# A change to a kernel

A Trainium2 kernel in raw Bass. Each change is traced through the code before it is run; then its result is given, and at the end why.

## The inputs

From the reference program:

~~~python
kernel_name = 'mk_macaron_d2_jaxref_r4_5e682b'
~~~

The reference program's inputs, by name, type and shape:

~~~text
L0_attn_x: float32 [2, 1024, 512]
L0_attn_Wq: float32 [512, 512]
L0_attn_bq: float32 [512]
L0_attn_Wk: float32 [128, 512]
L0_attn_bk: float32 [128]
L0_attn_Wv: float32 [128, 512]
L0_attn_bv: float32 [128]
L0_attn_Wo: float32 [512, 512]
L0_attn_bo: float32 [512]
L0_ffn_gate_w: float32 [512, 1536]
L0_ffn_up_w: float32 [512, 1536]
L0_ffn_down_w: float32 [1536, 512]
L0_ffn_gate_scale: float32 [1536]
L0_ffn_up_scale: float32 [1536]
L0_ffn_down_scale: float32 [512]
L1_attn_w_attn: float32 [512, 1536]
L1_attn_w_proj: float32 [512, 512]
L1_ffn_w_gate: float32 [2048, 512]
L1_ffn_w_up: float32 [2048, 512]
L1_ffn_w_down: float32 [512, 2048]
~~~

## The kernel

This version passes the check below. Parts that the changes do not touch are left out, as marked.

~~~python
from collections import defaultdict
from contextlib import ExitStack
import numpy as np
import concourse.bass as bass
from concourse import mybir
F32 = mybir.dt.float32
F32R = mybir.dt.float32r
F16 = mybir.dt.float16
BF16 = mybir.dt.bfloat16
FP8 = mybir.dt.float8e4
ALU = mybir.AluOpType
ACT = mybir.ActivationFunctionType
AX = mybir.AxisListType
P = 128
BATCH, SEQ, D = 2, 1024, 512
TOK = BATCH * SEQ
NT = TOK // P
ST = SEQ // P
KT = D // P
CH = 512
NC = TOK // CH
CT = CH // P
# ... lines 23 to 25 left out
VW = HD + 1
HALF = P // 2
EPS = 1e-5
MASKED = -1e30
FP8_TRN_MAX = 240.0
NAN_SCALE = 3.4e38 / 464.0
P_SCALE_LN = float(np.log(1024.0))
HI, LO = 0, 1
THREE = ((HI, HI), (HI, LO), (LO, HI))
STAGES = ("f0", "a0", "f0", "f1", "a1", "f1")
HIDDEN = {"f0": 1536, "f1": 2048}
WIDE = {"f0": 384, "f1": 256}
GROUPS = {n: HIDDEN[n] // WIDE[n] for n in HIDDEN}
MTS = {n: WIDE[n] // P for n in WIDE}
# ... lines 40 to 47 stand in the diff
def names_of_group(s, g):
    return "qk" if g == 0 or STAGES[s] == "a1" else "q"
class Beside:
    def __init__(self, plan):
        self.plan, self.waiting, self.running, self.every, self.ticks = plan, [], [], 1, 0
    def tick(self, start=True):
        for job in list(self.running):
            self.advance(job)
        self.ticks += 1
        if start and self.waiting and self.ticks % self.every == 0:
            self.start(self.waiting.pop(0))
    def start(self, job):
        self.running.append(job)
        self.advance(job)
    def advance(self, job):
        self.plan += job.pop(0)
# ... lines 64 to 66 left out
        return any(j is job for j in self.waiting + self.running)
# ... lines 68 to 73 left out
def make_plan():
    plan = []
# ... lines 76 to 99 left out
    def ffn(s):
        kind = STAGES[s]
        groups, mts = GROUPS[kind], MTS[kind]
        plan.append(("begin", s))
        weights.waiting += ffn_weights(s, 0, ("down",))
        pending = None
        def down(g, c):
            for i in range(CT):
                plan.append(("down", s, g, c, i))
                tick()
        for g in range(groups):
            for c in range(NC):
# ... lines 112 to 118 left out
                if c == 1 and g + 1 < groups:
                    weights.waiting += ffn_weights(s, g + 1, ("gate", "up", "down"))
# ... lines 121 to 125 left out
                for m in range(mts):
                    plan.append(("gu", s, g, c, m))
                    if m > 0:
                        plan.append(("a_lo", s, g, c, m - 1))
                        tick()
                plan.append(("a_lo", s, g, c, mts - 1))
                tick()
                if pending:
                    down(*pending)
                pending = (g, c)
        down(*pending)
# ... lines 137 to 139 left out
    def attention(s):
        grouped = STAGES[s] == "a0"
        norms.flush()
        plan.append(("begin", s))
        plan.append(("v_ones", s))
# ... lines 145 to 147 left out
        for b in range(BATCH):
            first, clears = Beside(plan), Beside(plan)
# ... lines 150 to 154 left out
            first.waiting += group_jobs(0)
            while first.waiting or first.running:
                first.tick()
# ... lines 158 to 161 left out
            for j in range(HPG):
                for n in "qk":
                    plan.append(("stack", s, b, n, 0, j))
            def row_unit(u):
                n, i = divmod(u, ST)
                if n < HEADS:
                    plan.append(("row", s, b, n, (u - AHEAD) % ST))
                    if i == ST - 1:
                        side.start([[], [("m_tp", s, b, n)], [("m_lo", s, b, n)]])
            if grouped:
                for t in range(ST):
                    plan.append(("bias_x", s, b, t))
            side = Beside(plan)
            if grouped:
                side.waiting += [[[("v_chunk", s, b, c)], [("v_turn", s, b, c)],
                                  [("v_out", s, b, c)]] for c in range(2)]
            else:
                side.waiting += [[[("v_tile", s, b, t)], [("v_out", s, b, t)]]
                                 for t in range(ST)]
            tiles, wait = len(side.waiting), 2
            for u in range(-wait, AHEAD):
                side.tick(start=(u + wait) * tiles // (AHEAD + wait)
                          != (u + wait - 1) * tiles // (AHEAD + wait))
                if u >= 0:
                    row_unit(u)
            side.flush()
            units = HPG * ST
            beside = {}
            last = (HPG - 1) * units
            behind = []
# ... lines 192 to 199 stand in the diff
                if at == 0 and g + 1 < HPG:
                    beside.update({u + 2 * k: job for k, job in enumerate(group_jobs(g + 1))})
                if at == 20 and g + 2 < HPG:
                    beside.update({u + 2 * k: job for k, job in
                                   enumerate(group_weights(s, b, g + 2))})
                if u == last + 2:
                    jobs = [split(s, "o", b, k) for k in range(KT)]
                    if b + 1 < BATCH:
                        jobs += group_weights(s, b + 1, 0) + group_weights(s, b + 1, 1)
                    else:
                        jobs += first_weights(s + 1)
                    step = (units - 4) // len(jobs)
                    beside.update({u + step * k: job for k, job in enumerate(jobs)})
                side.tick(start=False)
# ... lines 214 to 221 stand in the diff
                if g + 1 < HPG:
                    for j, when in enumerate((17, 18, 24, 31)):
                        if at == when:
                            for m in ("q" if grouped else "qk"):
                                plan.append(("stack", s, b, m, g + 1, j))
            for unit in behind:
                times_v(*unit)
            side.flush()
            if b + 1 < BATCH:
                beside_o.waiting += [split(s, "v", b + 1, k) for k in range(v_pieces)]
# ... lines 232 to 237 left out
            for t in range(ST):
# ... lines 239 to 242 left out
                plan.append(("oproj", s, b, t))
# ... lines 244 to 254 left out
    for s in range(len(STAGES)):
        (ffn if is_ffn(s) else attention)(s)
    return plan
RAISED = {
    "ln_stats": ("ln_bn", "ln_mv", "ln_ve", "ln_rs"), "ln_norm": ("ln_nm",),
    "ln_tp": ("ln_tp", "ln_hi"), "ln_lo": ("ln_lo",),
    "w_split": ("w_hi", "w_lo"), "q8": ("q_one", "q_half"),
    "q_a": ("q_low", "q_clp", "q_over"), "q_b": ("q_sum", "q_zero", "q_out"),
    "gu": ("gate", "up", "silu", "prod", "a_hi"), "a_lo": ("a_lo",),
    "clear": ("q_clear", "k_clear", "k_put"), "v_ones": ("v_ones",),
# ... lines 265 to 271 stand in the diff
def raised(step):
    kind = step[0]
    if kind == "down":
        return ("down", "dso", "x_pool") if STAGES[step[1]] == "f0" else ("down", "x_add")
    if kind == "piece_out":
        return ("rope", "qk_hi", "qk_lo") if STAGES[step[1]] == "a0" else ("qk_hi", "qk_lo")
    return RAISED.get(kind, ())
class Order:
    def __init__(self, plan):
        counts, kinds = defaultdict(int), defaultdict(int)
        self.value, self.place, self.names = {}, {}, set()
        for step in plan:
            for name in raised(step):
                counts[name] += 1
                self.value[name, step] = counts[name]
                self.names.add(name)
            self.place[step] = kinds[step[0]]
            kinds[step[0]] += 1
    def at(self, name, *step):
        return self.value[name, step]
    def nth(self, *step):
        return self.place[step]
def bank_turns(plan):
    banks, earlier, used = {}, {}, {}
    slots, accs, acc_at = list(range(6)), [6, 7], 0
    for step in plan:
        kind = step[0]
        width = 0
        if kind in ("gu",) or kind == "row" and (step[4] + 1) * P > CH:
            width = 2
        elif kind in ("ln_tp", "piece", "v_tile", "v_chunk", "v_turn", "row", "m_tp", "key",
                      "y_turn", "y_tp") or kind == "down" and step[4] >= 2:
            width = 1
        if width:
            age = {bank: n for n, bank in enumerate(slots)}
            first = min(range(6 - width + 1),
                        key=lambda i: max(age[j] for j in range(i, i + width)))
            mine = list(range(first, first + width))
            for bank in mine:
                slots.remove(bank)
                slots.append(bank)
        elif kind in ("down", "oproj") or kind == "pv" and step[4] == 0:
# ... lines 314 to 324 left out
def strip_turns(plan, size):
    place, before, at = {}, {}, defaultdict(int)
    held = defaultdict(list)
    for step in plan:
        if step[0] != "key" or step[5] > 0:
            continue
        unit = step[1:5]
        key = step[1:3]
        width = SEQ - unit[3] * P
        begin = at[key] if at[key] + width <= size else 0
        at[key] = end = begin + width
        place[unit] = (begin, end)
        over = [u for u, lo, hi in held[key] if lo < end and hi > begin]
        before[unit] = over[-1] if over else None
        held[key] = [(u, lo, hi) for u, lo, hi in held[key] if not (lo < end and hi > begin)]
        held[key].append((unit, begin, end))
# ... lines 341 to 344 left out
    def wait_ge(self, sem, value):
        if self.met.get(sem.name, 0) < value:
            self.met[sem.name] = value
            self.engine.wait_ge(sem, value)
def build(nc, a, out):
    plan = make_plan()
    order = Order(plan)
    at, nth = order.at, order.nth
    banks, bank_earlier = bank_turns(plan)
    e32_place, e32_before = strip_turns(plan, E32)
    with ExitStack() as ctx:
        def sbuf(scope, name, shape, dt=F32):
            return scope.enter_context(nc.sbuf_tensor(name, shape, dt))
        sem = {n: ctx.enter_context(nc.semaphore(n)) for n in sorted(order.names)}
        const = ctx.enter_context(nc.semaphore("const"))
        x_in = [ctx.enter_context(nc.semaphore(f"x_in{t}")) for t in range(NT)]
        raw_in = [ctx.enter_context(nc.semaphore(f"raw_in{i}")) for i in range(2)]
        stacked = {n: [ctx.enter_context(nc.semaphore(f"{n}_st{j}")) for j in range(HPG)]
                   for n in "qk"}
        m_in = [ctx.enter_context(nc.semaphore(f"m_in{i}")) for i in range(2)]
        scales_in = ctx.enter_context(nc.semaphore("scales_in"))
        bias_in = ctx.enter_context(nc.semaphore("bias_in"))
        stored = ctx.enter_context(nc.semaphore("stored"))
        x = sbuf(ctx, "x", [P, NT, D])
        hA = [sbuf(ctx, f"hA_{p}", [P, KT, SEQ], F32R) for p in ("hi", "lo")]
        wmem = sbuf(ctx, "wmem", [P, 2, 4, D], F32R)
# ... lines 371 to 379 stand in the diff
        minus_half = sbuf(ctx, "minus_half", [P, 1])
        p_scale = sbuf(ctx, "p_scale", [P, 1])
        def rounding_set(scope, tag):
            return ([sbuf(scope, f"{tag}q8{k}", [P, D], FP8) for k in range(2)],
                    [sbuf(scope, f"{tag}qb{k}", [P, D], BF16) for k in range(3)],
                    sbuf(scope, f"{tag}qz", [P, D]))
        psum = ctx.enter_context(nc.psum_tensor("psum", [P, 8, 512], F32))
        wflat = wmem[:].rearrange("p a b d -> p (a b d)")
        T = {}
        for s, kind in enumerate(STAGES):
            t = T[s] = {}
            with ExitStack() as sc:
                tag = f"s{s}{kind}"
                if is_ffn(s):
                    wn, parts, mts = KT * WIDE[kind], PARTS[kind], MTS[kind]
                    t["hB"] = [sbuf(sc, f"{tag}hB{p}", [P, KT, SEQ], F32R) for p in range(2)]
# ... lines 396 to 409 left out
                else:
# ... lines 411 to 413 left out
                    t["kst"] = sbuf(sc, f"{tag}kst", [P, HPG, SEQ], F32R)
                    t["qst"] = sbuf(sc, f"{tag}qst", [P, HPG, SEQ], F32R)
                    t["stage"] = {n: [sbuf(sc, f"{tag}{n}s{p}", [P, SEQ], F32R)
                                      for p in range(2)] for n in "qk"}
                    t["o_w"] = [[t["stage"]["qk"[k // 2]][p][:, k % 2 * D:(k % 2 + 1) * D]
                                 for k in range(KT)] for p in range(2)]
                    t["y"] = sbuf(sc, f"{tag}y", [P, ST, D])
                    t["rden"] = [sbuf(sc, f"{tag}rden{i}", [P, CT, 2]) for i in range(2)]
                    t["negmax"] = [sbuf(sc, f"{tag}negmax{i}", [P, ST]) for i in range(2)]
                    t["mrow"] = [[sbuf(sc, f"{tag}mrow{i}{p}", [ST, P], F32R) for p in range(2)]
                                 for i in range(2)]
                    if kind == "a0":
                        t["q_sets"] = [rounding_set(sc, tag)]
                        t["rope"] = {n: sbuf(sc, f"{tag}rope{n}", [P, SEQ]) for n in "qk"}
# ... lines 428 to 440 stand in the diff
                            if b + 1 < BATCH:
                                t["vw"].append([sbuf(part, f"{tag}vw{b + 1}{p}", [P, vp, D], F32R)
                                                for p in range(2)])
                            t["yT"].append([[sbuf(part, f"{tag}yT{b}{i}{p}", [P, KT, 2, P], F32R)
                                             for p in range(2)] for i in range(2)])
        def h_chunk(s, c):
            if is_ffn(s):
                return [q[:, :, c % 2 * CH:(c % 2 + 1) * CH] for q in (hA, T[s]["hB"])[c // 2]]
            return [q[:, :, c % 2 * CH:(c % 2 + 1) * CH] for q in hA]
        def last_piece(s, b, g, i):
# ... lines 451 to 462 left out
        def x_done(s, t):
# ... lines 464 to 467 left out
            if kind == "f0":
                return sem["x_pool"], at("x_pool", "down", s, GROUPS[kind] - 1, c, i)
            if kind == "f1":
                return sem["x_add"], at("x_add", "down", s, GROUPS[kind] - 1, c, i)
            return sem["x_add"], at("x_add", "oproj", s, t // ST, t % ST)
        def x_before(s, g, t):
# ... lines 474 to 476 left out
            return sem[name], at(name, "down", s, g - 1, t // CT, t % CT)
# ... lines 478 to 482 left out
        def w_place(s, name, g, i):
            if is_ffn(s):
                n = ("gate", "up", "down").index(name)
# ... lines 486 to 488 left out
            if name == "v":
                return [q[:, i, :] for q in T[s]["vw"][g]]
            return [T[s]["o_w"][p][i] for p in range(2)]
        def w_read(s, name, g, i):
            p = s - 1
            if is_ffn(s):
                if g >= 2:
                    return [(sem["down"], at("down", "down", s, g - 2, NC - 1, CT - 1))]
                if g == 1 or name == "down":
# ... lines 498 to 500 left out
                if is_ffn(p):
                    return [(sem["down"], at("down", "down", p, GROUPS[STAGES[p]] - 2, NC - 1,
                                             CT - 1))]
                return [(sem["proj"], at("proj", *last_piece(p, 1, HPG - 1, 3)))]
            if name in "qk":
# ... lines 506 to 510 left out
                return [(sem["down"], at("down", "down", p, GROUPS[STAGES[p]] - 2, NC - 1,
                                         CT - 1))]
            if name == "v":
                return [(sem["pv"], at("pv", "pv", s, 0, HEADS - 1, ST - 1))] if g else \
# ... lines 515 to 528 left out
        for step in plan:
# ... lines 530 to 540 left out
        for step in plan:
            if step[0] == "q8":
                s, name, g, _ = piece = step[1:]
                early = s > 0 and g == 0 and name != "down"
# ... lines 545 to 555 left out
        def raw_of(step):
            k = nth("w_in", *step)
            return raw[k % 2], raw_in[k % 2], 16 * (k // 2 + 1)
        def read_by(step, k):
            kind = step[0]
            if kind == "pv":
                return sem["y_take"], at("y_take", "take", *step[1:4])
# ... lines 563 to 567 left out
            if kind == "y_turn":
                return sem["y_fin"], at("y_fin", "y_fin", *step[1:])
# ... lines 570 to 573 left out
            name = {"gu": "prod", "row": "row_max", "key": "exp", "v_chunk": "v_bias",
                    "y_tp": "y_lo", "oproj": "x_add"}.get(kind)
            if kind == "down":
# ... lines 577 to 590 left out
            return (HPG * j + g, j, j) if STAGES[s] == "a0" else (n, j, n)
        def last_v(s):
            return (2 if STAGES[s] == "a0" else ST) - 1
        def halves(ps, width):
            return ps[:, 0:1, 0:width] if width <= CH else ps[:, :, 0:width // 2]
        def key_cols(jt):
            width = SEQ - jt * P
            cols = max(width, 2 * P)
            pieces = 1 if cols <= CH else 2
            return width, cols, pieces, cols // pieces
# ... lines 601 to 607 stand in the diff
                for before, k in bank_earlier[step]:
                    on.wait_ge(*read_by(before, k))
                first, n = banks[step][0], len(banks[step])
                return psum[:, first:first + n, :]
            def products(out_, terms, done):
                for n, (w, m) in enumerate(terms):
                    ins = pe.matmul(out_, w, m, start=n == 0, stop=n == len(terms) - 1)
                ins.then_inc(done, 1)
            def ln_tp(s, t):
                on.wait_ge(const, CONSTS)
                on.wait_ge(sem["ln_nm"], at("ln_nm", "ln_norm", s, t))
                ps = bank_of(("ln_tp", s, t))
                buf = tmp_of(("ln_norm", s, t))
                for k in range(KT):
                    ins = pe.transpose(ps[:, 0, k * P:(k + 1) * P], buf[:, k * P:(k + 1) * P],
                                       ident[:])
                ins.then_inc(sem["ln_tp"], 1)
            def gu(s, g, c, m):
# ... lines 626 to 628 left out
                ps = bank_of(("gu", s, g, c, m))
                on.wait_ge(sem["ln_lo"], at("ln_lo", "ln_lo", s, c * CT + CT - 1))
                for i, name in enumerate(("gate", "up")):
                    on.wait_ge(*w_ready(s, name, g))
                    views = [q.rearrange("p (k m) -> p k m", k=KT) for q in T[s]["w"][g % 2][i]]
                    products(ps[:, i, :], [(views[wp][:, k, m * P:(m + 1) * P], h[hp][:, k, :])
                                           for k in range(KT) for wp, hp in pairs], sem[name])
            def down(s, g, c, i):
# ... lines 637 to 639 left out
                ps = bank_of(("down", s, g, c, i))
                on.wait_ge(sem["a_lo"], at("a_lo", "a_lo", s, g, c, mts - 1))
                on.wait_ge(*w_ready(s, "down", g))
                wd = [q.rearrange("p (m d) -> p m d", m=mts) for q in T[s]["w"][g % 2][2]]
                act_ = T[s]["a"][(g * NC + c) % 2]
                products(ps[:, 0, :], [(act_[ap][:, m, i * P:(i + 1) * P], wd[wp][:, m, :])
                                       for m in range(mts) for ap, wp in pairs], sem["down"])
            def piece(s, b, n, g, i):
                first = 0 if n == "q" else 2
                cols = slice(i * CH // 2, (i + 1) * CH // 2)
                ps = bank_of(("piece", s, b, n, g, i))
                on.wait_ge(*w_ready(s, n, (b, g)))
                on.wait_ge(sem["ln_lo"], at("ln_lo", "ln_lo", s, (2 * b + i // 2) * CT + CT - 1))
                wv = [wmem[:, g % 2, first + p, :].rearrange("p (k m) -> p k m", k=KT)
                      for p in range(2)]
                products(ps[:, 0, 0:CH // 2], [(wv[wp][:, k, :], hA[hp][:, k, cols])
                                               for k in range(KT) for wp, hp in THREE],
                         sem["proj"])
            def v_tile(s, b, t):
                ps = bank_of(("v_tile", s, b, t))
                on.wait_ge(*w_ready(s, "v", b))
                on.wait_ge(sem["ln_lo"], at("ln_lo", "ln_lo", s, (2 * b + t // CT) * CT + CT - 1))
                vw = T[s]["vw"][b]
                products(ps[:, 0, :], [(hA[hp][:, k, t * P:(t + 1) * P], vw[wp][:, k, :])
                                       for k in range(KT) for wp, hp in THREE], sem["v_mm"])
            def v_chunk(s, b, c):
                ps = bank_of(("v_chunk", s, b, c))
                on.wait_ge(*w_ready(s, "v", b))
                on.wait_ge(sem["ln_lo"], at("ln_lo", "ln_lo", s, (2 * b + c) * CT + CT - 1))
                wv = [q[:, 0, :].rearrange("p (k m) -> p k m", k=KT) for q in T[s]["vw"][b]]
                products(ps[:, 0, :], [(wv[wp][:, k, :], hA[hp][:, k, c * CH:(c + 1) * CH])
                                       for k in range(KT) for wp, hp in THREE], sem["v_mm"])
            def v_turn(s, b, c):
                ps = bank_of(("v_turn", s, b, c))
                buf = tmp_of(("v_chunk", s, b, c))
                on.wait_ge(sem["v_bias"], at("v_bias", "v_chunk", s, b, c))
                for i in range(CT):
                    ins = pe.transpose(ps[:, 0, i * P:(i + 1) * P], buf[:, i * P:(i + 1) * P],
                                       ident[:])
                ins.then_inc(sem["v_tp"], 1)
            def row(s, b, n, i):
                q_st, k_st = T[s]["qst"], T[s]["kst"]
                g, j = divmod(n, HPG)
                width = (i + 1) * P
                cols = max(width, 2 * P)
                pieces = 1 if cols <= CH else 2
                ps = bank_of(("row", s, b, n, i))
                on.wait_ge(*stack_in("stack", s, b, "q", g, j))
# ... lines 688 to 698 stand in the diff
                pe.transpose(ps[0:ST, 0, 0:P], T[s]["negmax"][n % 2][:],
                             ident[:]).then_inc(sem["m_tp"], 1)
            def key(s, b, n, jt, z):
# ... lines 702 to 716 stand in the diff
                begin, end = e32_place[s, b, n, jt]
                e = T[s]["e32"][b][:, begin:end].rearrange("p (t c q) -> p t c q", c=2, q=HALF)
                _, _, pieces, _ = key_cols(jt)
                if jt == 0:
                    bank_of(("pv", s, b, n, jt))
                bank = banks["pv", s, b, n, 0][0]
# ... lines 723 to 728 stand in the diff
                                    stop=jt == ST - 1, skip_group_check=True)
                ins.then_inc(sem["pv"], 1)
            def y_turn(s, b, n):
                ysb = T[s]["ysb"][b][n % 2]
                ps = bank_of(("y_turn", s, b, n))
                on.wait_ge(sem["y_take"], at("y_take", "take", s, b, n))
                for i in range(CT):
                    ins = pe.transpose(ps[:, 0, i * P:i * P + HALF + VW],
                                       ysb[:, i * P:(i + 1) * P],
                                       ident[0:HALF + VW, 0:HALF + VW])
                ins.then_inc(sem["y_turn"], 1)
            def y_tp(s, b, t):
                y = T[s]["y"]
                ps = bank_of(("y_tp", s, b, t))
                on.wait_ge(sem["y_fin"], at("y_fin", "y_fin", s, b, HEADS - 1))
                for k in range(KT):
                    ins = pe.transpose(ps[:, 0, k * P:(k + 1) * P], y[:, t, k * P:(k + 1) * P],
                                       ident[:])
                ins.then_inc(sem["y_tp"], 1)
            def oproj(s, b, t):
                yt, o_w = T[s]["yT"][b][t // 2 % 2], T[s]["o_w"]
                ps = bank_of(("oproj", s, b, t))
                on.wait_ge(sem["y_lo"], at("y_lo", "y_tp", s, b, t // 2 * 2 + 1))
                on.wait_ge(*w_ready(s, "o", b))
                products(ps[:, 0, :], [(yt[yp][:, k, t % 2, :], o_w[wp][k]) for k in range(KT)
                                       for wp, yp in THREE], sem["o_proj"])
            steps = {"ln_tp": ln_tp, "gu": gu, "down": down, "piece": piece, "v_tile": v_tile,
                     "v_chunk": v_chunk, "v_turn": v_turn, "row": row, "m_tp": m_tp, "key": key,
                     "pv": pv, "y_turn": y_turn, "y_tp": y_tp, "oproj": oproj}
# ... lines 758 to 760 left out
        def scalar_program(act):
            on = Waits(act)
            def begin(s):
                if s:
                    on.wait_ge(*x_done(s - 1, NT - 1))
            def ln_tp(s, t):
                c = t // CT
                first, _ = banks["ln_tp", s, t][0], 0
                src = psum[:, first, :].rearrange("p (k q) -> p k q", k=KT)
                cols = slice(t % CT * P, (t % CT + 1) * P)
# ... lines 771 to 773 left out
                act.activation(h_chunk(s, c)[HI][:, :, cols], src,
# ... lines 775 to 781 left out
            def q8_(*piece):
                buf, landed, value = raw_of(piece)
                (one, half), _, _ = q_set_of(piece)
# ... lines 785 to 787 left out
                act.activation(one[:], buf[:], ACT.Copy,
# ... lines 789 to 791 left out
            def gu(s, g, c, m):
                t, k = T[s], nth("gu", s, g, c, m)
# ... lines 794 to 797 left out
                if STAGES[s] == "f0":
                    on.wait_ge(scales_in, 48 * (1 + (s > 0)))
                    mt = g * MTS["f0"] + m
                    act.activation(t["silu"][k % 2][:], psum[:, bank, :], ACT.Silu,
                                   scale=t["gs"][:, mt:mt + 1]).then_inc(sem["silu"], 1)
                else:
                    act.activation(t["silu"][k % 2][:], psum[:, bank, :],
                                   ACT.Silu).then_inc(sem["silu"], 1)
                n = g * NC + c
                if n >= 2:
                    g2, c2 = divmod(n - 2, NC)
                    on.wait_ge(sem["down"], at("down", "down", s, g2, c2, CT - 1))
# ... lines 810 to 818 left out
            def piece_out(s, b, n, g, i):
                cols = slice(i * CH // 2, (i + 1) * CH // 2)
                dst = T[s]["stage"][n][HI][:, cols]
# ... lines 822 to 826 left out
                else:
                    src = psum[:, banks["piece", s, b, n, g, i][0], 0:CH // 2]
# ... lines 829 to 831 left out
            def v_chunk(s, b, c):
                k = tmp_place["v_chunk", s, b, c]
                src = psum[:, banks["v_chunk", s, b, c][0], :]
# ... lines 835 to 839 left out
            def v_out(s, b, t):
                kv = T[s]["kv"]
                tiles = slice(t * CT, (t + 1) * CT) if kv == KV0 else slice(t, t + 1)
                fill, name = (("v_turn", s, b, t), "v_tp") if kv == KV0 else \
                    (("v_tile", s, b, t), "v_mm")
                src = psum[:, banks[fill][0], :].rearrange("p (t h d) -> p t h d", h=kv, d=HD)
                if b:
                    on.wait_ge(sem["pv"], at("pv", "pv", s, b - 1, HEADS - 1, ST - 1))
                on.wait_ge(sem[name], at(name, *fill))
                act.activation(T[s]["v"][:, tiles, :, 0:HD], src,
                               ACT.Copy).then_inc(sem["v_out"], 1)
            def m_tp(s, b, n):
                src = psum[0:ST, banks["m_tp", s, b, n][0], 0:P]
                k = nth("m_tp", s, b, n)
                if k >= 2 and n >= 2:
                    on.wait_ge(m_in[n % 2], 32 * (nth("m_lo", s, b, n) // 2))
                on.wait_ge(sem["m_tp"], at("m_tp", "m_tp", s, b, n))
                act.activation(T[s]["mrow"][n % 2][HI][:], src, ACT.Copy).then_inc(sem["m_hi"], 1)
            def key(s, b, n, jt, z):
                width, cols, pieces, pw = key_cols(jt)
                skip = cols - width
                begin_, _ = e32_place[s, b, n, jt]
                src = psum[:, banks["key", s, b, n, jt, z][0], skip:pw]
                before = e32_before[s, b, n, jt]
                on.wait_ge(const, CONSTS)
                if before:
                    on.wait_ge(sem["pv"], at("pv", "pv", *before))
                on.wait_ge(sem["v_out"], at("v_out", "v_out", s, b, last_v(s)))
                on.wait_ge(sem["s_k"], at("s_k", "key", s, b, n, jt, z))
                act.activation(T[s]["e32"][b][:, begin_ + z * pw:begin_ + (z + 1) * pw - skip],
                               src, ACT.Exp, bias=p_scale[:]).then_inc(sem["exp"], 1)
            def take(s, b, n):
                ysb, bank = T[s]["ysb"][b][n % 2], banks["pv", s, b, n, 0][0]
                if n >= 2:
                    on.wait_ge(sem["y_turn"], at("y_turn", "y_turn", s, b, n - 2))
                elif b:
                    on.wait_ge(sem["y_turn"], at("y_turn", "y_turn", s, b - 1, HEADS - 2 + n))
                on.wait_ge(sem["pv"], at("pv", "pv", s, b, n, ST - 1))
                act.activation(ysb[:], psum[0:HALF + VW, bank, :],
                               ACT.Copy).then_inc(sem["y_take"], 1)
            def y_tp(s, b, t):
                src = psum[:, banks["y_tp", s, b, t][0], :].rearrange(
                    "p (k t q) -> p k t q", k=KT, t=2)
                hi = T[s]["yT"][b][t // 2 % 2][HI]
# ... lines 884 to 888 left out
            steps = {"begin": begin, "ln_tp": ln_tp, "w_split": w_split, "q8": q8_, "gu": gu,
                     "piece_out": piece_out, "v_chunk": v_chunk, "v_out": v_out, "m_tp": m_tp,
                     "key": key, "take": take, "y_tp": y_tp}
# ... lines 892 to 894 left out
        def vector_program(dve):
            on = Waits(dve)
            def begin(s):
# ... lines 898 to 911 left out
            def ln_lo(s, t):
                c = t // CT
                src = psum[:, banks["ln_tp", s, t][0], :].rearrange("p (k q) -> p k q", k=KT)
                cols = slice(t % CT * P, (t % CT + 1) * P)
                hi, lo = [q[:, :, cols] for q in h_chunk(s, c)]
# ... lines 917 to 921 left out
            def q_a(*piece):
                k, m = nth("q_a", *piece), FP8_TRN_MAX
                (one, half), (low, clp, over), _ = q_set_of(piece)
# ... lines 925 to 927 left out
                dve.tensor_scalar(low[:], one[:], m, -m, ALU.min,
# ... lines 929 to 935 left out
            def q_b(*piece):
                k = nth("q_b", *piece)
                _, (low, _, over), zero = q_set_of(piece)
                on.wait_ge(sem["q_low"], k + 1)
                on.wait_ge(sem["q_over"], k + 1)
                dve.scalar_tensor_tensor(low[:], over[:], 2.0, low[:], ALU.mult,
                                         ALU.add).then_inc(sem["q_sum"], 1)
# ... lines 943 to 945 left out
            def gu(s, g, c, m):
                t, k = T[s], nth("gu", s, g, c, m)
# ... lines 948 to 953 left out
                if STAGES[s] == "f0":
                    on.wait_ge(scales_in, 48 * (1 + (s > 0)))
                    mt = g * MTS["f0"] + m
                    dve.scalar_tensor_tensor(prod[:], psum[:, bank, :], t["us"][:, mt:mt + 1],
                                             silu[:], ALU.mult,
                                             ALU.mult).then_inc(sem["prod"], 1)
                else:
                    dve.tensor_tensor(prod[:], psum[:, bank, :], silu[:],
                                      ALU.mult).then_inc(sem["prod"], 1)
            def a_lo(s, g, c, m):
                t, k, n = T[s], nth("gu", s, g, c, m), g * NC + c
                if n >= 2:
                    g2, c2 = divmod(n - 2, NC)
                    on.wait_ge(sem["down"], at("down", "down", s, g2, c2, CT - 1))
# ... lines 968 to 971 left out
            def down(s, g, c, i):
                step = ("down", s, g, c, i)
                t, tile = T[s], c * CT + i
                src = psum[:, banks[step][0], :]
                if STAGES[s] == "f0":
                    k = nth(*step)
                    before = [b for b in plan_downs[s] if nth(*b) == k - 2]
# ... lines 979 to 981 left out
                    on.wait_ge(sem["down"], at("down", *step))
                    dve.scalar_tensor_tensor(t["dso"][k % 2][:], src, 0.5, t["ds"][:], ALU.mult,
                                             ALU.mult).then_inc(sem["dso"], 1)
                else:
                    on.wait_ge(*x_before(s, g, tile))
                    on.wait_ge(sem["down"], at("down", *step))
                    dve.scalar_tensor_tensor(x[:, tile, :], src, 0.5, x[:, tile, :], ALU.mult,
                                             ALU.add).then_inc(sem["x_add"], 1)
            plan_downs = {s: [p for p in plan if p[:2] == ("down", s)] for s in range(len(STAGES))}
            def clear(s, j):
                q_st, k_st = T[s]["qst"], T[s]["kst"]
                dve.memset(q_st[3 * HD:P, j, :].bitcast(F32), 0.0).then_inc(sem["q_clear"], 1)
                dve.memset(k_st[3 * HD:P, j, :].bitcast(F32), 0.0).then_inc(sem["k_clear"], 1)
                on.wait_ge(sem["k_clear"], at("k_clear", "clear", s, j))
                dve.memset(k_st[3 * HD:3 * HD + 2, j, :].bitcast(F32),
# ... lines 997 to 1003 left out
            def piece_out(s, b, n, g, i):
                t = T[s]
                step = ("piece_out", s, b, n, g, i)
                cols = slice(i * CH // 2, (i + 1) * CH // 2)
                src = psum[:, banks["piece", s, b, n, g, i][0], 0:CH // 2]
                hi, lo = [q[:, cols] for q in t["stage"][n]]
                if STAGES[s] == "a0":
# ... lines 1011 to 1016 left out
                    dve.scalar_tensor_tensor(buf[:, 0:CH // 2], src, col, t["rope"][n][:, cols],
                                             ALU.add, ALU.mult).then_inc(sem["rope"], 1)
# ... lines 1019 to 1023 left out
                stage_read(s, b, n, g)
                on.wait_ge(sem["qk_hi"], at("qk_hi", *step))
                if n == "q":
                    dve.scalar_tensor_tensor(lo, src, scale, hi.bitcast(F32), ALU.mult,
                                             ALU.subtract).then_inc(sem["qk_lo"], 1)
                else:
                    dve.tensor_tensor(lo, src, hi.bitcast(F32),
                                      ALU.subtract).then_inc(sem["qk_lo"], 1)
            def row(s, b, n, i):
                step = ("row", s, b, n, i)
                first, k = banks[step][0], len(banks[step])
# ... lines 1035 to 1043 stand in the diff
                if n >= 2:
                    on.wait_ge(m_in[n % 2], 32 * (nth("m_lo", s, b, n) // 2))
                dve.tensor_tensor(lo[:], psum[0:ST, banks["m_tp", s, b, n][0], 0:P],
                                  hi[:].bitcast(F32), ALU.subtract).then_inc(sem["m_lo"], 1)
            def y_fin(s, b, n):
                head, _, _ = head_of(s, n)
                y = T[s]["y"][:].rearrange("p (i c) d -> p i c d", c=2)
                src = psum[:, banks["y_turn", s, b, n][0], :].rearrange("p (i c w) -> p i c w",
                                                                        c=2, w=HALF)
                rden = T[s]["rden"][n % 2]
                on.wait_ge(sem["y_turn"], at("y_turn", "y_turn", s, b, n))
# ... lines 1055 to 1058 left out
                on.wait_ge(sem["y_rec"], at("y_rec", "y_fin", s, b, n))
                dve.tensor_tensor(y[:, :, :, head * HD:(head + 1) * HD], src[:, :, :, 0:HD],
                                  rden[:].unsqueeze(3).to_broadcast([P, CT, 2, HD]),
                                  ALU.mult).then_inc(sem["y_fin"], 1)
            def y_tp(s, b, t):
                src = psum[:, banks["y_tp", s, b, t][0], :].rearrange(
                    "p (k t q) -> p k t q", k=KT, t=2)
                half = slice(t % 2 * HALF, (t % 2 + 1) * HALF)
                hi, lo = [q[:, :, :, half] for q in T[s]["yT"][b][t // 2 % 2]]
# ... lines 1068 to 1072 left out
            def oproj(s, b, t):
                tile = b * ST + t
                src = psum[:, banks["oproj", s, b, t][0], :]
                if STAGES[s] == "a0":
                    on.wait_ge(sem["x_pool"], at("x_pool", "bias_x", s, b, t))
                else:
                    on.wait_ge(*x_done(s - 1, tile))
                on.wait_ge(sem["o_proj"], at("o_proj", "oproj", s, b, t))
                dve.tensor_tensor(x[:, tile, :], src, x[:, tile, :],
                                  ALU.add).then_inc(sem["x_add"], 1)
            steps = {"begin": begin, "ln_stats": ln_stats, "ln_norm": ln_norm, "ln_lo": ln_lo,
                     "q_a": q_a, "q_b": q_b, "gu": gu, "a_lo": a_lo, "down": down,
                     "clear": clear, "piece_out": piece_out, "row": row, "m_lo": m_lo,
                     "y_fin": y_fin, "y_tp": y_tp, "oproj": oproj}
            for kind, *where in plan:
                if kind in steps:
                    steps[kind](*where)
# ... lines 1090 to 1111 stand in the diff
            def ln_stats(s, t):
                on.wait_ge(const, CONSTS)
                on.wait_ge(sem["ln_mv"], at("ln_mv", "ln_stats", s, t))
                pool.tensor_scalar(rstd[:, t:t + 1], meanvar[:, t, 1:2], EPS, None,
                                   ALU.add).then_inc(sem["ln_ve"], 1)
                on.wait_ge(sem["ln_ve"], at("ln_ve", "ln_stats", s, t))
                pool.tensor_tensor(rstd[:, t:t + 1], rstd[:, t:t + 1], minus_half[:, 0:1],
                                   ALU.pow).then_inc(sem["ln_rs"], 1)
            def w_split(*piece):
                buf, _, _ = raw_of(piece)
# ... lines 1122 to 1127 left out
            def q_b(*piece):
                k = nth("q_b", *piece)
# ... lines 1130 to 1133 left out
                _, (low, _, _), zero = q_set_of(piece)
                pool.tensor_tensor(w_place(*piece)[0], low[:], zero[:],
                                   ALU.add).then_inc(sem["q_out"], 1)
            def down(s, g, c, i):
                if STAGES[s] != "f0":
                    return
                step, tile = ("down", s, g, c, i), c * CT + i
                on.wait_ge(*x_before(s, g, tile))
                on.wait_ge(sem["ln_nm"], at("ln_nm", "ln_norm", s, tile))
                on.wait_ge(sem["dso"], at("dso", *step))
                pool.tensor_tensor(x[:, tile, :], x[:, tile, :], T[s]["dso"][nth(*step) % 2][:],
# ... lines 1145 to 1150 stand in the diff
                on.wait_ge(sem["ln_nm"], at("ln_nm", "ln_norm", s, tile))
                on.wait_ge(bias_in, 6 * 16)
# ... lines 1153 to 1159 stand in the diff
        def sync_program(sp):
            on = Waits(sp)
            def begin(s):
                if s:
                    on.wait_ge(*x_done(s - 1, NT - 1))
                t = T[s]
                if STAGES[s] == "f0":
                    sp.dma_start(t["gs"][:], a["gscale"]).then_inc(scales_in, 16)
                    sp.dma_start(t["us"][:], a["uscale"]).then_inc(scales_in, 16)
                    sp.dma_start(t["ds"][:],
# ... lines 1170 to 1179 left out
            def w_in(*piece):
                buf, landed, _ = raw_of(piece)
                k = nth("w_in", *piece)
# ... lines 1183 to 1185 left out
            def stack(s, b, n, g, j):
# ... lines 1187 to 1192 left out
                if g > 0:
                    on.wait_ge(sem["s_k"], at("s_k", "key", s, b, (g - 1) * HPG + j, ST - 1, 0))
                elif b > 0:
                    on.wait_ge(sem["s_k"],
                               at("s_k", "key", s, b - 1, (HPG - 1) * HPG + j, ST - 1, 0))
                for r, part in enumerate(order_):
                    sp.dma_start(st[r * HD:(r + 1) * HD, j, :].bitcast(F32),
                                 t["stage"][n][part][j * HD:(j + 1) * HD, :].bitcast(F32)
# ... lines 1201 to 1213 left out
            steps = {"begin": begin, "x_in": x_in_, "w_in": w_in, "stack": stack, "m_lo": m_lo}
# ... lines 1215 to 1221 left out
        with nc.Block() as block:
            block.sync(sync_program)
            block.tensor(tensor_program)
            block.scalar(scalar_program)
            block.vector(vector_program)
            block.gpsimd(gpsimd_program)
def rope_table():
    inv = np.float32(10000.0) ** (np.float32(-2.0) * np.arange(HD // 2, dtype=np.float32)
                                  / np.float32(HD))
    theta = np.arange(SEQ, dtype=np.float32)[:, None] * inv[None, :]
    table = np.tile((np.cos(theta) + np.sin(theta)).T, (2 * HPG, 1)).astype(np.float32)
    return np.stack([table / np.sqrt(np.float32(HD)), table]).astype(np.float32)
def layouts(i):
    def gate(w, gw):
        n = w.shape[1] // gw
        return w.reshape(KT, P, n, gw).transpose(2, 1, 0, 3).reshape(n, P, KT * gw)
    def down(w, gw):
        n = w.shape[0] // gw
        return w.reshape(n, gw // P, P, D).transpose(0, 2, 1, 3).reshape(n, P, gw // P * D)
    def cols(w):
        n = w.shape[1] // P
# ... lines 1243 to 1245 left out
    def regroup(w):
        return w.reshape(*w.shape[:-1], HPG, HPG, HD).swapaxes(-3, -2).reshape(w.shape)
    wa = i["L1_attn_w_attn"]
    return {
        "x": i["L0_attn_x"].reshape(TOK, D),
        "gate0": gate(i["L0_ffn_gate_w"], 384), "up0": gate(i["L0_ffn_up_w"], 384),
        "down0": down(i["L0_ffn_down_w"], 384),
# ... lines 1253 to 1256 left out
        "down1": down(i["L1_ffn_w_down"].T, 256),
        "q0": cols(regroup(i["L0_attn_Wq"].T)), "k0": cols(i["L0_attn_Wk"].T),
        "v0": cols(i["L0_attn_Wv"].T), "o0": rows(i["L0_attn_Wo"].T),
        "bq": regroup(i["L0_attn_bq"]).reshape(HPG, P).T, "bk": i["L0_attn_bk"].reshape(P, 1),
        "bv": i["L0_attn_bv"].reshape(P, 1), "bo": i["L0_attn_bo"],
        "q1": cols(wa[:, 0:D]), "k1": cols(wa[:, D:2 * D]), "v1": rows(wa[:, 2 * D:3 * D]),
# ... lines 1263 to 1265 left out
def kernel(**inputs):
# ... lines 1267 to 1271 left out
    aps = {n[3:]: nc.dram_tensor(n, v.shape, F32, kind="ExternalInput").ap() for n, v in arrays.items()}
# ... lines 1273 to 1275 left out
    return r.results[0]["out"].reshape(BATCH, SEQ, D)
~~~

## The check

Each version is built for the chip and then run in the instruction-level simulator with its race detector on. The run must end, and the outputs must be finite and agree with the reference within bounds. A version can fail by a data race, a semaphore race, a deadlock, NaN or inf, wrong values, a read of memory that it has not written, or a refusal by the build. The simulator fills memory that was never written with NaN and refuses most reads of bytes that still belong to an earlier tile. The race detector takes semaphore waits and drains, with what follows from them, as order. Queue order serves between TensorE's matmuls and transposes, except in the row-tile case below; on another engine it does not order a compute instruction's write after an earlier compute instruction's read, whatever the distance. It also counts as data races, when nothing orders them, two engines on one PSUM bank and 32-partition quadrant, reads included; two matmuls from different row tiles of one tiling mode into one bank and quadrant; and two Pool instructions in which different Q7 cores both read or both write the same 16 partitions, the cores being counted from each operand's start partition. A wait on an engine's compute instruction covers its earlier compute instructions. Most reads of SBUF or PSUM bytes last written under another tensor's name are refused, padding included.

## Change 1, to the kernel above

~~~diff
--- before.py
+++ after.py
@@ -40,8 +40,8 @@
 PARTS = {"f0": 1, "f1": 2}
 AHEAD = 12
 FIRST_ROW, LAST_ROW = -AHEAD % ST, (ST - 1 - AHEAD) % ST
-PV_LAG = 2
-E32 = 6144
+PV_LAG = 3
+E32 = 5632
 CLEAR_UNITS = HPG * ST
 def is_ffn(s):
     return STAGES[s][0] == "f"
@@ -192,8 +192,8 @@
             def times_v(n, jt):
                 plan.append(("pv", s, b, n, jt))
                 if jt == ST - 1:
-                    plan.append(("take", s, b, n))
-                    side.start([[], [("y_turn", s, b, n)], [("y_fin", s, b, n)]])
+                    side.start([[], [("take", s, b, n)], [], [], [("y_turn", s, b, n)],
+                                [("y_fin", s, b, n)]])
             for u in range(HEADS * ST):
                 n, i = divmod(u, ST)
                 g, at = divmod(u, units)
@@ -214,8 +214,10 @@
                 row_unit(u + AHEAD)
                 for z in range(1 if SEQ - i * P <= CH else 2):
                     plan.append(("key", s, b, n, i, z))
+                plan.append(("e_mask", s, b, n, i))
                 behind.append((n, i))
-                if len(behind) > PV_LAG:
+                if len(behind) > PV_LAG and i % 2 == 1:
+                    times_v(*behind.pop(0))
                     times_v(*behind.pop(0))
                 if u in beside:
                     side.start(beside.pop(u))
@@ -265,7 +267,7 @@
     "piece": ("proj",), "v_tile": ("v_mm",), "v_chunk": ("v_mm", "v_bias"), "v_turn": ("v_tp",),
     "v_out": ("v_out",), "bias_x": ("x_pool",),
     "row": ("s_q", "row_max"), "m_tp": ("m_tp", "m_hi"), "m_lo": ("m_lo",),
-    "key": ("s_k", "exp"), "pv": ("pv",), "take": ("y_take",), "y_turn": ("y_turn",),
+    "key": ("s_k", "exp"), "e_mask": ("e_mask",), "pv": ("pv",), "take": ("y_take",), "y_turn": ("y_turn",),
     "y_fin": ("y_rec", "y_fin"),
     "y_tp": ("y_tp", "y_hi", "y_lo"), "oproj": ("o_proj", "x_add"),
 }
@@ -371,9 +373,7 @@
         raw = [sbuf(ctx, f"raw{i}", [P, D]) for i in range(2)]
         tmp = [sbuf(ctx, f"tmp{i}", [P, D]) for i in range(2)]
         ident = sbuf(ctx, "ident", [P, P])
-        ident_b = sbuf(ctx, "ident_b", [P, P], BF16)
-        mask_q = sbuf(ctx, "mask_q", [P, P], BF16)
-        mask_k = sbuf(ctx, "mask_k", [P, P], BF16)
+        mask_q = sbuf(ctx, "mask_q", [P, SEQ], BF16)
         stats = sbuf(ctx, "stats", [P, CT, 6])
         meanvar = sbuf(ctx, "meanvar", [P, NT, 2])
         rstd = sbuf(ctx, "rstd", [P, NT])
@@ -428,13 +428,15 @@
                         t["bcol"] = sbuf(sc, f"{tag}bcol", [P, 4 + 1 + 1])
                         t["bo"] = sbuf(sc, f"{tag}bo", [P, D])
                     vp = 1 if kind == "a0" else KT
-                    t["vw"], t["e32"], t["ysb"], t["yT"] = [], [], [], []
+                    t["vw"], t["e32"], t["masked"], t["ysb"], t["yT"] = [], [], [], [], []
                     with ExitStack() as part:
                         t["vw"].append([sbuf(part, f"{tag}vw0{p}", [P, vp, D], F32R)
                                         for p in range(2)])
                     for b in range(BATCH):
                         with ExitStack() as part:
                             t["e32"].append(sbuf(part, f"{tag}e32{b}", [P, E32]))
+                            t["masked"].append([sbuf(part, f"{tag}masked{b}{i}", [P, SEQ], BF16)
+                                                for i in range(2)])
                             t["ysb"].append([sbuf(part, f"{tag}ysb{b}{i}", [HALF + VW, CH])
                                              for i in range(2)])
                         with ExitStack() as part:
@@ -601,7 +603,7 @@
         scale = float(1.0 / np.sqrt(np.float32(HD)))
         x_rows = a["x"].rearrange("(t p) d -> t p d", p=P)
         out_rows = out.rearrange("(t p) d -> t p d", p=P)
-        CONSTS = 10
+        CONSTS = 6
         def tensor_program(pe):
             on = Waits(pe)
             def bank_of(step):
@@ -688,11 +690,9 @@
                 on.wait_ge(*stack_in(*k_stack(s, b, n)))
                 pw = cols // pieces
                 for z in range(pieces):
-                    pe.matmul(ps[:, z, 0:pw], q_st[:, j, i * P:(i + 1) * P],
-                              k_st[:, j, z * pw:(z + 1) * pw], start=True, stop=True)
-                end = width - (pieces - 1) * pw
-                pe.matmul(ps[:, pieces - 1, end - P:end], ident_b[:], mask_q[:], start=False,
-                          stop=True, skip_group_check=True).then_inc(sem["s_q"], 1)
+                    ins = pe.matmul(ps[:, z, 0:pw], q_st[:, j, i * P:(i + 1) * P],
+                                    k_st[:, j, z * pw:(z + 1) * pw], start=True, stop=True)
+                ins.then_inc(sem["s_q"], 1)
             def m_tp(s, b, n):
                 ps = bank_of(("m_tp", s, b, n))
                 on.wait_ge(sem["row_max"], at("row_max", "row", s, b, n, LAST_ROW))
@@ -702,15 +702,12 @@
                 q_st, k_st = T[s]["qst"], T[s]["kst"]
                 j = n % HPG
                 width, cols, pieces, pw = key_cols(jt)
-                q0, skip = SEQ - cols, cols - width
+                q0 = SEQ - cols
                 ps = bank_of(("key", s, b, n, jt, z))
                 on.wait_ge(m_in[n % 2], 32 * (nth("m_lo", s, b, n) // 2 + 1))
-                ins = pe.matmul(ps[:, 0, 0:pw], k_st[:, j, jt * P:(jt + 1) * P],
-                                q_st[:, j, q0 + z * pw:q0 + (z + 1) * pw], start=True, stop=True)
-                if z == 0:
-                    ins = pe.matmul(ps[:, 0, skip:skip + P], ident_b[:], mask_k[:], start=False,
-                                    stop=True, skip_group_check=True)
-                ins.then_inc(sem["s_k"], 1)
+                pe.matmul(ps[:, 0, 0:pw], k_st[:, j, jt * P:(jt + 1) * P],
+                          q_st[:, j, q0 + z * pw:q0 + (z + 1) * pw], start=True,
+                          stop=True).then_inc(sem["s_k"], 1)
             def pv(s, b, n, jt):
                 _, _, kv = head_of(s, n)
                 v = T[s]["v"]
@@ -723,6 +720,7 @@
                 on.wait_ge(sem["v_ones"], at("v_ones", "v_ones", s))
                 on.wait_ge(sem["v_out"], at("v_out", "v_out", s, b, last_v(s)))
                 on.wait_ge(sem["exp"], at("exp", "key", s, b, n, jt, pieces - 1))
+                on.wait_ge(sem["e_mask"], at("e_mask", "e_mask", s, b, n, jt))
                 for c in range(2):
                     ins = pe.matmul(psum[c * HALF:c * HALF + VW, bank, jt * HALF:CH],
                                     v[:, jt, kv, :], e[:, :, c, :], start=jt == 0,
@@ -1035,9 +1033,17 @@
                 if i == FIRST_ROW and n >= 2:
                     on.wait_ge(sem["m_tp"], at("m_tp", "m_tp", s, b, n - 2))
                 on.wait_ge(sem["s_q"], at("s_q", *step))
-                dve.tensor_reduce(T[s]["negmax"][n % 2][:, i:i + 1],
-                                  halves(psum[:, first:first + k, :], (i + 1) * P), AX.XY,
-                                  ALU.max, negate=True).then_inc(sem["row_max"], 1)
+                width = (i + 1) * P
+                scores = halves(psum[:, first:first + k, :], width)
+                bare = dict(z=scores.shape[1])
+                turn = nth(*step)
+                if turn >= 2:
+                    on.wait_ge(sem["row_max"], turn - 1)
+                dve.tensor_tensor_reduce(
+                    T[s]["masked"][b][turn % 2][:, 0:width].rearrange("p (z w) -> p z w", **bare), scores,
+                    mask_q[:, SEQ - width:SEQ].rearrange("p (z w) -> p z w", **bare), -1.0,
+                    -MASKED, ALU.add, ALU.min,
+                    T[s]["negmax"][n % 2][:, i:i + 1]).then_inc(sem["row_max"], 1)
             def m_lo(s, b, n):
                 hi, lo = T[s]["mrow"][n % 2]
                 on.wait_ge(sem["m_hi"], at("m_hi", "m_tp", s, b, n))
@@ -1090,22 +1096,16 @@
         def gpsimd_program(pool):
             on = Waits(pool)
             pool.memset(ident[:], 0.0).then_inc(const, 1)
-            pool.memset(ident_b[:], 0.0).then_inc(const, 1)
             pool.memset(mask_q[:], 0.0).then_inc(const, 1)
-            pool.memset(mask_k[:], 0.0).then_inc(const, 1)
             pool.memset(minus_half[:], -0.5).then_inc(const, 1)
             pool.memset(p_scale[:], P_SCALE_LN).then_inc(const, 1)
-            pool.wait_ge(const, 6)
-            for one in (ident, ident_b):
-                pool.affine_select(out=one[:], in_=one[:], compare_op=ALU.not_equal, fill=1.0,
-                                   base=0, pattern=[[-1, P]],
-                                   channel_multiplier=1).then_inc(const, 1)
-            pool.affine_select(out=mask_q[:], in_=mask_q[:], compare_op=ALU.is_ge, fill=MASKED,
+            pool.wait_ge(const, 4)
+            pool.affine_select(out=ident[:], in_=ident[:], compare_op=ALU.not_equal, fill=1.0,
                                base=0, pattern=[[-1, P]],
                                channel_multiplier=1).then_inc(const, 1)
-            pool.affine_select(out=mask_k[:], in_=mask_k[:], compare_op=ALU.is_ge, fill=MASKED,
-                               base=0, pattern=[[1, P]],
-                               channel_multiplier=-1).then_inc(const, 1)
+            pool.affine_select(out=mask_q[:, SEQ - P:SEQ], in_=mask_q[:, SEQ - P:SEQ],
+                               compare_op=ALU.is_ge, fill=MASKED, base=0, pattern=[[-1, P]],
+                               channel_multiplier=1).then_inc(const, 1)
             def begin(s):
                 if s:
                     on.wait_ge(*x_done(s - 1, NT - 1))
@@ -1145,6 +1145,13 @@
                                    ALU.add).then_inc(sem["x_pool"], 1)
             def v_ones(s):
                 pool.memset(T[s]["v"][:, :, :, HD:VW], 1.0).then_inc(sem["v_ones"], 1)
+            def e_mask(s, b, n, jt):
+                begin, _ = e32_place[s, b, n, jt]
+                block = T[s]["e32"][b][:, begin:begin + P]
+                on.wait_ge(sem["exp"], at("exp", "key", s, b, n, jt, 0))
+                pool.affine_select(out=block, in_=block, compare_op=ALU.is_ge, fill=0.0, base=0,
+                                   pattern=[[1, P]],
+                                   channel_multiplier=-1).then_inc(sem["e_mask"], 1)
             def bias_x(s, b, t):
                 tile = b * ST + t
                 on.wait_ge(*x_done(s - 1, tile))
@@ -1153,7 +1160,8 @@
                 pool.tensor_tensor(x[:, tile, :], x[:, tile, :], T[s]["bo"][:],
                                    ALU.add).then_inc(sem["x_pool"], 1)
             steps = {"begin": begin, "ln_stats": ln_stats, "w_split": w_split, "q_b": q_b,
-                     "down": down, "v_ones": v_ones, "bias_x": bias_x}
+                     "down": down, "v_ones": v_ones, "bias_x": bias_x,
+                     "e_mask": e_mask}
             for kind, *where in plan:
                 if kind in steps:
                     steps[kind](*where)
~~~

### Trace

1. The diff, in order.
 - Constants: PV_LAG 2 to 3, E32 6144 to 5632.
 - `times_v`: `take` moves into the `side` job, with `y_turn` and `y_fin` later.
 - Unit loop: an `e_mask` step follows the keys; pv steps go in pairs at odd i.
 - RAISED: new semaphore `e_mask`.
 - SBUF: ident_b and mask_k go; mask_q becomes [P, SEQ] bf16; `masked` [P, SEQ] bf16 x2 per batch.
 - CONSTS 10 to 6.
 - PE row and key lose their mask matmuls; pv waits on `e_mask`.
 - DVE row becomes `tensor_tensor_reduce` with mask_q, accumulating into negmax.
 - Pool: fewer constants, new `e_mask`.

2. Do constants reach 6? There are four memsets (ident, mask_q, minus_half, p_scale), then `pool.wait_ge(const, 4)`, then two selects: 6. The old count was 6 + 4 = 10. DVE row now reads mask_q with no const wait of its own. PE's `ln_tp` waits `const, CONSTS` before any row matmul, and the row waits `s_q`, so the order follows transitively.

3. Is the row mask right? For i=0, width=128 and mask_q[:, 896:1024] is the triangle. For i=4, width=640: scores are [P,2,320], the mask slice is columns 384..1023, and its last 128 columns fall on the diagonal block; the rest are zero. For i=7 all 1024 columns are used. Read in argument order, the operation is -(s + mask), min-reduced from 1e30, which gives -max as before. Masked entries come to 1e30, inside bf16's range. The bf16 copy is never read; negmax is fp32.

4. Operand legality: one PSUM input (scores) and one SBUF bf16 input, with SBUF outputs. At most one tensor input from PSUM is what the Trainium skill's PSUM page allows VectorE. All start at partition 0. The Trainium skill does not describe this builder method, so its signature stays a residual risk. The accumulating op is min into fp32, hardly a low-precision sum.

5. Reuse of `masked`: turn t writes slot t%2 and waits `row_max` ≥ t-1, which is exactly turn t-2's value (raised to t-2+1). Turn 2 waits 1. Each batch has 16*8=128 turns, so parity carries over from masked[0] to masked[1] at the same address. PSUM reuse still goes through `row_max`, raised by the new instruction.

6. Does `masked` overlap live scratch? With X the scope base, e32 is X..X+22528, masked to 26624, ysb to 30720.
 - In a1 the following scope holds vw[1] at X..16384 and yT[0] at 16384..32768, so masked[1] lies on yT[0].
 - PE reads yT[0] in oproj of b=0, which precedes rows of b=1 in PE's queue; the DVE row waits a later `s_q`, and a wait covers the engine's earlier instructions. The ACT and DVE yT writes precede those oproj through `y_lo`.
 - In the other direction, yT[0] over masked[0]: PE `y_tp` waits the last `y_fin`, a DVE step after all rows of b=0.
 - vw[1] lies wholly inside e32, and `key` on ACT waits `v_out`.
 - In a0, vw[1]+yT[0] end at 20480, below masked.
 - For the preceding FFN, the stacks needed by rows are issued after SP's `begin`, which waits `x_done(s - 1, NT - 1)`. Nothing is left unordered here.

7. Space, a0, in bytes per partition.
 - Shared: x 32768, hA 32768, wmem 16384, raw 4096, tmp 4096, ident 512, mask_q 2048, small items about 296, together 92968.
 - Stage: kst, qst, stage and y at 16384 each = 65536; rden and negmax 128; mrow 2048; rounding set 6144; rope 8192; bcol 24; bo 2048; scope 30720; together 114840.
 - v is in left-out lines; with HD=32 and four kv heads it would be 8*4*33*4 = 4224.
 - Total 212032, against about 212,800: roughly 750 bytes spare. It is close and rests on unseen lines. For a1 the yT scope (32768) already exceeds the e32 scope, so a1 grows only by the constants' 1280.

8. Strips and the pair schedule. `behind` has length 1,2,3,4 at i=0..3; at i=3 two pop, leaving 2; then 3, 4, pop. At most three units are outstanding when a strip is placed. The widest three are 1024+896+768=2688. A wrap starts at 0 with less than 1024 wasted, so outstanding strips start above 5632-1023-2688=1921, while the new strip ends by 1024. Thus `e32_before` always names a pv earlier in the plan. Example: head 0 fills 0..4608, head 1 jt=0 takes 4608..5632, and jt=1 goes to 0. At the end, units 6 and 7 of head 15 drain through `for unit in behind`.

9. Is `e_mask` ordered and correct? It waits `exp` of z=0, whose piece covers at least 128 columns (jt=7: 256-128; jt=0: 512). A z=1 exp writes other columns. pv waits both `exp` and `e_mask`; the next exp on those bytes waits pv of `before`, hence also Pool's write. The condition q - k >= 0 with fill 0.0 keeps the causal half. The select runs in place on identical partitions, so each core keeps its own 16. Bytes carry the name e32 throughout.

10. Can exp overflow now that the upper half of the diagonal is unmasked beforehand? It would need a future score about 81 above the row maximum (88 less ln 1024). Normalised inputs make that unlikely.

11. The delayed `take`. Head n's last pv is at unit (n+1, 1); take falls at i=2, y_turn at i=5, y_fin at i=6. The next pv on that accumulator bank is head n+2, popped at i=3 of that head, long after; it waits `y_take`. `take` n+2 waits y_turn n, also earlier in the plan. Between y_turn and y_fin, unit i=5 allocates a two-bank row and one key bank, plus perhaps a projection piece, out of six slots. The last heads finish by `side.flush()` before oproj. Every wait traced points to an earlier plan step, so no cycle appears.

12. Removed matmuls: `s_q` and `s_k` now rise on the last score matmul. Both row pieces are covered by the second's completion, since matmuls complete in order. `end` and `skip` have no remaining PE use in row or key.

13. Weighing: no fault found. The riskiest new access is `masked` over old yT bytes, closed by `on.wait_ge(sem["s_q"], at("s_q", *step))`. The remaining doubts are the tight a0 space and the unseen builder's treatment of `tensor_tensor_reduce`. The forecast is a pass.

Verdict before the run: it passes the check (chance of passing: 77 in 100).

### Result

The version passed the check. It also gave the right result on a Trainium2 chip.

## Why change 1 passed

A near version failed with a data race:

~~~text
RaceCondition: Single-core race (core 0)
WRITE(s1a0masked0) without proper synchronization with prior op WRITE(s1a0masked0) which is DVE instruction #465, but this WRITE is only synchronized with DVE instructions through #464.
[cut]
~~~

From that version to this one:

~~~diff
--- before.py
+++ after.py
@@ -42,5 +42,5 @@
 FIRST_ROW, LAST_ROW = -AHEAD % ST, (ST - 1 - AHEAD) % ST
 PV_LAG = 3
-E32 = 6144
+E32 = 5632
 CLEAR_UNITS = HPG * ST
 def is_ffn(s):
@@ -436,5 +436,6 @@
                         with ExitStack() as part:
                             t["e32"].append(sbuf(part, f"{tag}e32{b}", [P, E32]))
-                            t["masked"].append(sbuf(part, f"{tag}masked{b}", [P, SEQ], BF16))
+                            t["masked"].append([sbuf(part, f"{tag}masked{b}{i}", [P, SEQ], BF16)
+                                                for i in range(2)])
                             t["ysb"].append([sbuf(part, f"{tag}ysb{b}{i}", [HALF + VW, CH])
                                              for i in range(2)])
@@ -1036,6 +1037,9 @@
                 scores = halves(psum[:, first:first + k, :], width)
                 bare = dict(z=scores.shape[1])
+                turn = nth(*step)
+                if turn >= 2:
+                    on.wait_ge(sem["row_max"], turn - 1)
                 dve.tensor_tensor_reduce(
-                    T[s]["masked"][b][:, 0:width].rearrange("p (z w) -> p z w", **bare), scores,
+                    T[s]["masked"][b][turn % 2][:, 0:width].rearrange("p (z w) -> p z w", **bare), scores,
                     mask_q[:, SEQ - width:SEQ].rearrange("p (z w) -> p z w", **bare), -1.0,
                     -MASKED, ALU.add, ALU.min,
~~~

The easiest place to break is `masked`, a scratch output that nothing reads. Every `row` writes it from DVE, and `s_q` only says that PE has filled the scores. PE fills a different bank, so it need not have waited for the preceding row's `row_max`.

The near version had one `masked` buffer per batch and no wait between rows. Its message shows a second write to `s1a0masked0` while DVE instruction #465, an earlier write of it, was covered only through #464. The later write is not numbered; likely it is the next `row`'s `tensor_tensor_reduce`.

This version writes `T[s]["masked"][b][turn % 2]` and adds `on.wait_ge(sem["row_max"], turn - 1)`. Turn t raises `row_max` to t + 1, so turn t - 2, the last writer of that slot, raises it to t - 1: turn 2 waits 1 and turn 3 waits 2. The wait names exactly the earlier writer. The previous turn uses the other buffer and may still be in flight. Two buffers without the wait, or the wait with one buffer, were not run.

The deciding rule comes from the message: queue order on DVE does not order two writes of the same bytes. The Trainium skill's VectorE page likewise warns that the drain does not make a same-engine read-after-write safe. The chip run gave the right result.

The trace in hindsight. The forecast was right. Step 5 decided it: "turn t writes slot t%2 and waits `row_max` ≥ t-1, which is exactly turn t-2's value" recounts correctly, and it is the ordering that the near version lacked. Step 13 named a different riskiest access, the old yT bytes. 

The result settles the doubts of steps 4 and 7: the builder takes `tensor_tensor_reduce` with these operands, and a0 fits. Step 7's 4224 bytes for `v`, and so its spare bytes, rested on left-out lines. Step 10's bound on future scores was a judgement about the inputs, settled for the tested ones only.

To carry over. When an instruction gains a full-size output that nothing reads, check that output for write-after-write on its own engine: rotate the buffer and wait on the completion of the turn that last wrote the same slot.
